# A change to a kernel

A Trainium2 kernel in Tile for eight cores. Each change is traced through the code before it is run; then its result is given, and at the end why.

## The inputs

From the reference program:

~~~python
kernel_name = 'mk_prb_d1_jaxref_r8_fab4a4'
_drawn_inputs = setup_float32
def setup_float32(seed: int=0):
    np.random.seed(seed)
    _w = jnp.asarray
    def _L0_attn_setup():
        import jax, jax.numpy as jnp
        import numpy as np
        EPS = 1e-08
        GROUPS = 128
        def log_g(x):
            return jnp.where(x >= 0, jnp.log(jax.nn.relu(x) + 0.5 + EPS), -jax.nn.softplus(-x) + EPS)
        def grouped_linear(x, W):
            B, S, D = x.shape
            G = W.shape[0]
            xg = x.reshape(B, S, G, D // G)
            y = jnp.einsum('bsgi,goi->bsgo', xg, W)
            return y.reshape(B, S, -1)
        def parallel_scan_log(log_coeffs, log_values):
            a_star = jnp.cumsum(log_coeffs + EPS, axis=1)
            log_h0_plus_b_star = jax.lax.cumlogsumexp(log_values - a_star, axis=1)
            return jnp.exp(a_star + log_h0_plus_b_star)
        key = jax.random.key(0)
        k_x, k_f, k_i, k_h = jax.random.split(key, 4)
        B, S, D, H = (4, 1024, 128, 128)
        din_g, dout_g = (D // GROUPS, H // GROUPS)
        fan_in = din_g
        bound = 1.0 / np.sqrt(fan_in)
        x_t = jax.random.normal(k_x, (B, S, D), dtype=jnp.float32)
        Wf = jax.random.uniform(k_f, (GROUPS, dout_g, din_g), jnp.float32, -bound, bound)
        Wi = jax.random.uniform(k_i, (GROUPS, dout_g, din_g), jnp.float32, -bound, bound)
        Wh = jax.random.uniform(k_h, (GROUPS, dout_g, din_g), jnp.float32, -bound, bound)
        return {'x_t': x_t, 'Wf': Wf, 'Wi': Wi, 'Wh': Wh}
    _L0_attn_in = _L0_attn_setup()
    def _L0_ffn_setup():
        import jax, jax.numpy as jnp
        import numpy as np
        TOP_K = 2
        key = jax.random.key(0)
        ks = jax.random.split(key, 5)
        B, T, D, F, E = (4, 256, 128, 512, 8)
        s = 0.02
        return {'x': jax.random.normal(ks[0], (B, T, D), jnp.float32), 'gate_w': jax.random.normal(ks[1], (D, E), jnp.float32) * s, 'w1': jax.random.normal(ks[2], (E, D, F), jnp.float32) * s, 'w3': jax.random.normal(ks[3], (E, D, F), jnp.float32) * s, 'w2': jax.random.normal(ks[4], (E, F, D), jnp.float32) * s}
    _L0_ffn_in = _L0_ffn_setup()
    _d = {'L0_attn_x_t': _L0_attn_in['x_t'], 'L0_attn_Wf': _L0_attn_in['Wf'], 'L0_attn_Wi': _L0_attn_in['Wi'], 'L0_attn_Wh': _L0_attn_in['Wh'], 'L0_ffn_gate_w': _L0_ffn_in['gate_w'], 'L0_ffn_w1': _L0_ffn_in['w1'], 'L0_ffn_w3': _L0_ffn_in['w3'], 'L0_ffn_w2': _L0_ffn_in['w2']}
    _x0 = _d['L0_attn_x_t']
    _d['L0_attn_x_t'] = jax.random.normal(jax.random.fold_in(jax.random.key(0), 1), (8, 256, 128), dtype=_x0.dtype)
    del _x0
    return _d
def setup_float32(seed=0):
    import zlib
    import numpy as np
    out = dict(_drawn_inputs(seed))
    spreads = {}
    factors = {'L0_ffn_gate_w': 8.0,
     'L0_ffn_w1': 8.0,
     'L0_ffn_w3': 8.0,
     'L0_ffn_w2': 8.0,
     'L0_attn_Wf': 6.197,
     'L0_attn_Wi': 5.353}
    for name, (base, spread) in spreads.items():
        noise = np.random.default_rng([zlib.crc32(name.encode()), seed]).standard_normal(out[name].shape)
        drawn = base * np.exp(spread * noise) if base else spread * noise
        out[name] = jnp.asarray(drawn.astype(out[name].dtype))
    for name, factor in factors.items():
        out[name] = (out[name] * factor).astype(out[name].dtype)
    return out
def setup_inputs():
    return {k: jnp.asarray(v).astype(jnp.bfloat16) for k, v in setup_float32(0).items()}
~~~

## The kernel

This version passes the check below.

~~~python
import concourse.bass as bass
import concourse.tile as tile
from concourse import mybir
from concourse import replica_groups as rg
from concourse.libnrt import PhysicalAddress
FP32 = mybir.dt.float32
BF16 = mybir.dt.bfloat16
ALU = mybir.AluOpType
ACTF = mybir.ActivationFunctionType
AX = mybir.AxisListType
ET = mybir.EngineType
B, S, D, E, F = 8, 256, 128, 8, 512
LN_EPS = 1e-5
EPS = 1e-8
C = 96
def input_shard_spec():
    return {"L0_attn_x_t": (("core_a", "core_b", "hbm"), None, None)}
def kernel(tc, ins, outs):
    nc = tc.nc
    with (
        tc.tile_pool(name="const", bufs=1) as cp,
        tc.tile_pool(name="work", bufs=1) as wp,
        tc.tile_pool(name="rot", bufs=4) as rp,
        tc.tile_pool(name="ps_m", bufs=2, space=bass.MemoryType.PSUM) as ps_m,
        tc.tile_pool(name="ps_1", bufs=2, space=bass.MemoryType.PSUM) as ps_1,
        tc.tile_pool(name="ps_3", bufs=2, space=bass.MemoryType.PSUM) as ps_3,
        tc.tile_pool(name="ps_y", bufs=1, space=bass.MemoryType.PSUM) as ps_y,
        tc.tile_pool(name="ps_o", bufs=1, space=bass.MemoryType.PSUM) as ps_o,
    ):
        body(tc, nc, ins, outs[0], cp, wp, rp, ps_m, ps_1, ps_3, ps_y, ps_o)
def body(tc, nc, ins, out, cp, wp, rp, ps_m, ps_1, ps_3, ps_y, ps_o):
    x = ins["L0_attn_x_t"]
    V, A, G, T = nc.vector, nc.scalar, nc.gpsimd, nc.tensor
    ordered = tc.manual_schedule(engines={ET.PE, ET.Activation, ET.DVE, ET.Pool, ET.SP})
    ordered.__enter__()
    x_sb = cp.tile([128, 2, D], BF16, name="x_sb")
    nc.sync.dma_start(out=x_sb[:], in_=x[0].rearrange("(p j) d -> p j d", j=2))
    g_sb = cp.tile([128, E], BF16, name="g_sb")
    A.dma_start(out=g_sb[:], in_=ins["L0_ffn_gate_w"][:, :])
    A.preload_act_table_set("natural_log_exp_and_others")
    wb = cp.tile([128, 2], BF16, name="wb")
    wa = cp.tile([128, 4], FP32, name="wa")
    wn = cp.tile([128, 1], FP32, name="wn")
    A.dma_start(out=wb[:, 0:1], in_=ins["L0_attn_Wf"].rearrange("g o i -> g (o i)"))
    nc.sync.dma_start(out=wb[:, 1:2], in_=ins["L0_attn_Wi"].rearrange("g o i -> g (o i)"))
    G.dma_start(out=wa[:, 2:3], in_=ins["L0_attn_Wh"].rearrange("g o i -> g (o i)"))
    w1 = cp.tile([128, E, F], BF16, name="w1")
    w3 = cp.tile([128, E, F], BF16, name="w3")
    w2 = cp.tile([128, E, 4, D], BF16, name="w2")
    for e0 in range(0, E, 2):
        sl = slice(e0, e0 + 2)
        nc.sync.dma_start(out=w1[:, sl, :], in_=ins["L0_ffn_w1"][sl].rearrange("e d f -> d e f"))
        nc.sync.dma_start(out=w3[:, sl, :], in_=ins["L0_ffn_w3"][sl].rearrange("e d f -> d e f"))
        nc.sync.dma_start(
            out=w2[:, sl, :, :], in_=ins["L0_ffn_w2"][sl].rearrange("e (p c) d -> p e c d", c=4)
        )
    warm = cp.tile([128, 512], BF16, name="warm")
    V.memset(warm[:], 0.0)
    ones = cp.tile([128, 128], BF16, name="ones")
    V.memset(ones[:], 1.0)
    eps_c = cp.tile([128, 1], FP32, name="eps_c")
    V.memset(eps_c[:], LN_EPS)
    rep = cp.tile([128, 2, 8], FP32, name="rep")
    V.memset(rep[:], 3.0e38)
    every = cp.tile([128, 8, S], BF16, name="every")
    V.memset(every[:], 0.0)
    ident = cp.tile([128, 128], BF16, name="ident")
    G.memset(ident[:], 0.0)
    G.affine_select(
        out=ident[:], in_=ident[:], compare_op=ALU.not_equal, fill=1.0,
        base=0, pattern=[[-1, 128]], channel_multiplier=1,
    )
    upper = cp.tile([128, 128], BF16, name="upper")
    G.affine_select(
        out=upper[:], in_=ones[:], compare_op=ALU.is_ge, fill=0.0,
        base=0, pattern=[[1, 128]], channel_multiplier=-1,
    )
    slot_i = cp.tile([128, C], mybir.dt.int32, name="slot_i")
    G.iota(slot_i[:], pattern=[[1, C]], base=1, channel_multiplier=0)
    slot = cp.tile([128, C], BF16, name="slot")
    G.tensor_copy(out=slot[:], in_=slot_i[:])
    cc_cm = tc.collective(
        replica_groups=[list(range(8))], shared_outs=[every[:]], sems=1
    )
    cc = cc_cm.__enter__()
    def warmup(k, w=512):
        wps = ps_1.tile([128, 512], FP32, name="wps", tag="h1")
        for _ in range(k):
            T.matmul(wps[:, :w], lhsT=warm[:, :128], rhs=warm[:, :w], start=True, stop=True)
    warmup(4)
    st = wp.tile([128, 2, 6], FP32, name="st")
    mv = wp.tile([128, 2, 2], FP32, name="mv")
    for j in range(2):
        V.bn_stats(out=st[:, j, :], in_=x_sb[:, j, :])
    for j in range(2):
        V.bn_aggr(out=mv[:, j, :], in_=st[:, j, :])
    xT_ps = ps_m.tile([128, 2, 128], BF16, name="xT_ps", tag="m")
    for j in range(2):
        T.transpose(xT_ps[:, j, :], x_sb[:, j, :], ident[:])
    lg_ps = ps_m.tile([128, 3, E], FP32, name="lg_ps", tag="m")
    T.matmul(lg_ps[:, 2, :], lhsT=ones[:], rhs=g_sb[:], start=True, stop=True)
    o_ps = ps_o.tile([128, 2, D], FP32, name="o_ps")
    T.matmul(o_ps[:], lhsT=ident[:], rhs=x_sb[:], start=True, stop=False, skip_group_check=True)
    warmup(1)
    warmup(1, 192)
    xT = wp.tile([128, 2, 128], BF16, name="xT")
    A.copy(out=xT[:], in_=xT_ps[:])
    gc = wp.tile([128, E], FP32, name="gc")
    V.scalar_tensor_tensor(
        out=gc[:], in0=lg_ps[:, 2, :], scalar=-1.0 / D, in1=g_sb[:], op0=ALU.mult, op1=ALU.add
    )
    rstd = wp.tile([128, 2], FP32, name="rstd")
    lnv = wp.tile([128, 2], FP32, name="lnv")
    A.activation(out=lnv[:], in_=mv[:, :, 1], func=ACTF.Ln, bias=eps_c[:])
    A.activation(out=rstd[:], in_=lnv[:], func=ACTF.Exp, scale=-0.5)
    G.tensor_copy(out=wa[:, 0:2], in_=wb[:])
    G.tensor_scalar(out=wn[:], in0=wa[:, 2:3], scalar1=-1.0, scalar2=None, op0=ALU.mult)
    G.tensor_scalar(out=wa[:, 3:4], in0=wa[:, 2:3], scalar1=0.5, scalar2=None, op0=ALU.mult)
    gh = wp.tile([128, E], BF16, name="gh")
    V.tensor_copy(out=gh[:], in_=gc[:])
    gl = wp.tile([128, E], BF16, name="gl")
    V.tensor_tensor(out=gl[:], in0=gc[:], in1=gh[:], op=ALU.subtract)
    for j in range(2):
        T.matmul(lg_ps[:, j, :], lhsT=xT[:, j, :], rhs=gh[:], start=True, stop=False)
        T.matmul(lg_ps[:, j, :], lhsT=xT[:, j, :], rhs=gl[:], start=False, stop=True)
    warmup(1, 320)
    xn = wp.tile([128, 2, D], BF16, name="xn")
    xnT_ps = ps_m.tile([128, 2, 128], BF16, name="xnT_ps", tag="m")
    for j in range(2):
        V.tensor_scalar(
            out=xn[:, j, :], in0=x_sb[:, j, :], scalar1=mv[:, j, 0:1],
            scalar2=rstd[:, j : j + 1], op0=ALU.subtract, op1=ALU.mult,
        )
        T.transpose(xnT_ps[:, j, :], xn[:, j, :], ident[:])
    warmup(4)
    z = lg_ps[:, 0:2, :]
    t8 = wp.tile([128, 2, 8], FP32, name="t8")
    for j in range(2):
        V.max(out=t8[:, j, :], in_=z[:, j, :])
    V.tensor_copy(out=rep[:, :, 0:2], in_=t8[:, :, 0:2])
    ar = wp.tile([128, 2, E], FP32, name="ar")
    V.tensor_tensor(
        out=ar[:], in0=z, in1=t8[:, :, 0:1].to_broadcast([128, 2, E]), op=ALU.subtract
    )
    xnT = wp.tile([128, 2, 128], BF16, name="xnT")
    V.tensor_copy(out=xnT[:], in_=xnT_ps[:])
    xa = xnT[:].rearrange("d j p -> d (j p)")
    V.tensor_tensor(
        out=ar[:], in0=ar[:], in1=rstd[:].unsqueeze(2).to_broadcast([128, 2, E]), op=ALU.mult
    )
    ex = wp.tile([128, 2, E], FP32, name="ex")
    A.activation(out=ex[:], in_=ar[:], func=ACTF.Exp)
    ab = wp.tile([128, 2, S], FP32, name="ab")
    for k in range(2):
        V.tensor_scalar(
            out=ab[:, k, :], in0=xa, scalar1=wa[:, k : k + 1], scalar2=-40.0,
            op0=ALU.mult, op1=ALU.max,
        )
        A.activation(out=ab[:, k, :], in_=ab[:, k, :], func=ACTF.Exp, scale=-1.0)
    uu = wp.tile([128, 2, S], FP32, name="uu")
    for k in range(2):
        G.tensor_scalar(
            out=uu[:, k, :], in0=xa, scalar1=wa[:, k : k + 1], scalar2=-40.0,
            op0=ALU.mult, op1=ALU.min,
        )
    G.tensor_tensor(out=uu[:, 0, :], in0=uu[:, 0, :], in1=uu[:, 1, :], op=ALU.subtract)
    zr = wp.tile([128, 2, E], FP32, name="zr")
    for j in range(2):
        V.match_replace(
            out=zr[:, j, :], in_to_replace=rep[:, j, :], in_values=z[:, j, :], imm_value=3.0e38
        )
    A.activation(out=ab[:], in_=ab[:], func=ACTF.Ln, bias=1.0)
    A.preload_act_table_set("silu_and_others")
    pairs = lambda ap: ap.rearrange("p j (g k) -> p g j k", k=2)
    mk = wp.tile([128, 4, 2, 2], BF16, name="mk")
    V.tensor_tensor(out=mk[:], in0=pairs(zr[:]), in1=pairs(z), op=ALU.is_gt)
    pos_ps = ps_m.tile([128, 24], FP32, name="pos_ps", tag="m")
    pv = pos_ps[:, 0:16].rearrange("p (g j k) -> p g j k", g=4, j=2)
    nv = pos_ps[:, 16:24].rearrange("p (g k) -> p g k", g=4)
    T.matmul(pv[:, :, 0, :], lhsT=upper[:], rhs=mk[:, :, 0, :], start=True, stop=True)
    T.matmul(pv[:, :, 1, :], lhsT=upper[:], rhs=mk[:, :, 1, :], start=True, stop=False)
    T.matmul(pv[:, :, 1, :], lhsT=ones[:], rhs=mk[:, :, 0, :], start=False, stop=True)
    for j in range(2):
        T.matmul(nv, lhsT=ones[:], rhs=mk[:, :, j, :], start=j == 0, stop=j == 1)
    warmup(2)
    posm = wp.tile([128, 16, 2], BF16, name="posm")
    V.tensor_tensor(
        out=posm[:], in0=pos_ps[:, 0:16].unsqueeze(2).to_broadcast([128, 16, 2]),
        in1=mk[:].rearrange("p g j k -> p (g j k)").unsqueeze(2).to_broadcast([128, 16, 2]),
        op=ALU.mult,
    )
    P = wp.tile([128, 4, 2, 2, C], BF16, name="P")
    Pw = wp.tile([128, 4, 2, 2, C], BF16, name="Pw")
    wi = wp.tile([128, 16, 2], BF16, name="wi")
    slots = slot[:].rearrange("p (s d) -> p s d", d=2).unsqueeze(1).to_broadcast([128, 4, C // 2, 2])
    def per_slot(t, g):
        return t[:, g].rearrange("p j k (s d) -> p (j k) s d", d=2)
    def per_token(t, g):
        return t[:, 4 * g : 4 * g + 4, :].unsqueeze(2).to_broadcast([128, 4, C // 2, 2])
    def choose(g):
        V.tensor_tensor(out=per_slot(P, g), in0=slots, in1=per_token(posm, g), op=ALU.is_equal)
    def weigh(g, eng):
        eng.tensor_tensor(
            out=per_slot(Pw, g), in0=per_slot(P, g), in1=per_token(wi, g), op=ALU.mult
        )
    xg = wp.tile([128, E, C], BF16, name="xg")
    PT = wp.tile([128, E, 2, 128], BF16, name="PT")
    xg_pss, PT_pss = {}, {}
    def gather(g, pool, tag):
        xg_ps = xg_pss[g] = pool.tile([128, 2, C], FP32, name="xg_ps", tag=tag)
        for j in range(2):
            T.matmul(xg_ps[:], lhsT=xn[:, j, :], rhs=P[:, g, j], start=j == 0, stop=j == 1)
    def gather_out(g, eng, k0=0, k1=2):
        (eng.copy if eng is A else eng.tensor_copy)(
            out=xg[:, 2 * g + k0 : 2 * g + k1, :], in_=xg_pss[g][:, k0:k1, :]
        )
    def flip(g):
        PT_ps = PT_pss[g] = ps_m.tile([128, 2, 2, 128], BF16, name="PT_ps", tag="m")
        for k in range(2):
            for j in range(2):
                T.transpose(PT_ps[:C, k, j, :], Pw[:, g, j, k, :], ident[:])
    def flip_out(g, eng):
        (eng.copy if eng is A else eng.tensor_copy)(
            out=PT[:C, 2 * g : 2 * g + 2], in_=PT_pss[g][:C]
        )
    h1s, h3s, s1s, hhs = {}, {}, {}, {}
    y_all = ps_y.tile([128, 4, D], FP32, name="y_all")
    def mm1(e):
        h1 = h1s[e] = ps_1.tile([128, 4, C], FP32, name="h1", tag="h1")
        for c in range(4):
            T.matmul(h1[:, c, :], lhsT=w1[:, e, c::4], rhs=xg[:, e, :], start=True, stop=True)
    def mm3(e):
        h3 = h3s[e] = ps_3.tile([128, 4, C], FP32, name="h3", tag="h3")
        for c in range(4):
            T.matmul(h3[:, c, :], lhsT=w3[:, e, c::4], rhs=xg[:, e, :], start=True, stop=True)
    def silu(e):
        s1 = s1s[e] = rp.tile([128, 4, C], BF16, name="s1", tag="s1")
        A.activation(out=s1[:], in_=h1s[e][:], func=ACTF.Silu)
    def mult(e):
        hh = hhs[e] = rp.tile([128, 4, C], BF16, name="hh", tag="hh")
        V.tensor_tensor(out=hh[:], in0=s1s[e][:], in1=h3s[e][:], op=ALU.mult)
    def mm2(e):
        for c in range(4):
            T.matmul(
                y_all[:C, e % 4, :], lhsT=hhs[e][:, c, :], rhs=w2[:, e, c, :],
                start=c == 0, stop=c == 3, skip_group_check=True,
            )
    y_sb = wp.tile([128, E, D], BF16, name="y_sb")
    def y_out(e):
        A.copy(out=y_sb[:C, e, :], in_=y_all[:C, e % 4, :])
    def scatter(e):
        for j in range(2):
            T.matmul(
                o_ps[:, j, :], lhsT=PT[:C, e, j, :], rhs=y_sb[:C, e, :], start=False,
                stop=False, skip_group_check=True,
            )
    cnt = wp.tile([128, 1], FP32, name="cnt")
    cnt_i = wp.tile([128, 1], mybir.dt.int32, name="cnt_i")
    exm = wp.tile([128, 4, 2, 2], FP32, name="exm")
    den = wp.tile([128, 2], FP32, name="den")
    rden = wp.tile([128, 2], FP32, name="rden")
    V.reduce_max(out=cnt[:], in_=nv, axis=AX.XY)
    choose(0)
    gather(0, ps_3, "h3")
    V.tensor_copy(out=cnt_i[:], in_=cnt[:])
    choose(1)
    gather(1, ps_3, "h3")
    gather_out(0, V, 0, 1)
    V.tensor_tensor(out=exm[:], in0=pairs(ex[:]), in1=mk[:], op=ALU.mult)
    gather_out(0, V, 1, 2)
    V.reduce_sum(out=den[:], in_=exm[:].rearrange("p g j k -> p j g k"), axis=AX.XY)
    gather_out(1, V)
    V.reciprocal(out=rden[:], in_=den[:])
    for j in range(2):
        V.tensor_scalar(
            out=wi[:].rearrange("p (g j k) d -> p g j k d", g=4, j=2)[:, :, j],
            in0=exm[:, :, j, :].unsqueeze(3).to_broadcast([128, 4, 2, 2]),
            scalar1=rden[:, j : j + 1], scalar2=None, op0=ALU.mult,
        )
    n_max = nc.values_load(cnt_i[0:1, 0:1])
    with tc.If(n_max > C):
        posq = wp.tile([128, 2, E], FP32, name="posq")
        wiq = wp.tile([128, 2, E], FP32, name="wiq")
        p1 = wp.tile([128, 2, 2, C], BF16, name="p1")
        un = lambda t: t[:, :, 0].rearrange("p (g j k) -> p g j k", g=4, j=2)
        G.tensor_copy(out=pairs(posq[:]), in_=un(posm))
        G.tensor_copy(out=pairs(wiq[:]), in_=un(wi))
        with tc.For_i(1, -(-S // C)) as _:
            G.tensor_scalar(out=posq[:], in0=posq[:], scalar1=-float(C), scalar2=None, op0=ALU.add)
            with tc.For_i(0, E) as e:
                ee = bass.ds(e, 1)
                for j in range(2):
                    G.tensor_scalar(
                        out=p1[:, 0, j, :], in0=slot[:], scalar1=posq[:, j, ee], scalar2=None,
                        op0=ALU.is_equal,
                    )
                    G.tensor_scalar(
                        out=p1[:, 1, j, :], in0=p1[:, 0, j, :], scalar1=wiq[:, j, ee],
                        scalar2=None, op0=ALU.mult,
                    )
                q_ps = y_all[:, 1, :C]
                for j in range(2):
                    T.matmul(
                        q_ps, lhsT=xn[:, j, :], rhs=p1[:, 0, j, :], start=j == 0, stop=j == 1
                    )
                xq = rp.tile([128, C], BF16, name="xq", tag="xq")
                A.copy(out=xq[:], in_=q_ps)
                q1 = ps_1.tile([128, 4, C], FP32, name="q1", tag="h1")
                q3 = ps_3.tile([128, 4, C], FP32, name="q3", tag="h3")
                for w, q in ((w1, q1), (w3, q3)):
                    for c in range(4):
                        T.matmul(
                            q[:, c, :], lhsT=w[:, ee, c::4].rearrange("d o f -> d (o f)"),
                            rhs=xq[:], start=True, stop=True,
                        )
                sq = rp.tile([128, 4, C], FP32, name="sq", tag="sq")
                A.activation(out=sq[:], in_=q1[:], func=ACTF.Silu)
                vq = rp.tile([128, 4, C], FP32, name="vq", tag="vq")
                A.copy(out=vq[:], in_=q3[:])
                hq = rp.tile([128, 4, C], BF16, name="hq", tag="hq")
                G.tensor_tensor(out=hq[:], in0=sq[:], in1=vq[:], op=ALU.mult)
                for c in range(4):
                    T.matmul(
                        y_all[:C, 0, :], lhsT=hq[:, c, :],
                        rhs=w2[:, ee, c, :].rearrange("p o d -> p (o d)"),
                        start=c == 0, stop=c == 3, skip_group_check=True,
                    )
                yq = rp.tile([128, D], BF16, name="yq", tag="y")
                A.copy(out=yq[:C], in_=y_all[:C, 0, :])
                t_ps = ps_m.tile([128, 2, 128], BF16, name="t_ps", tag="m")
                for j in range(2):
                    T.transpose(t_ps[:C, j, :], p1[:, 1, j, :], ident[:])
                tq = rp.tile([128, 2, 128], BF16, name="tq", tag="tq")
                A.copy(out=tq[:C], in_=t_ps[:C])
                for j in range(2):
                    T.matmul(
                        o_ps[:, j, :], lhsT=tq[:C, j, :], rhs=yq[:C], start=False,
                        stop=False, skip_group_check=True,
                    )
    th = wp.tile([128, 2, S], FP32, name="th")
    tt = wp.tile([128, 2, S], FP32, name="tt")
    hm = wp.tile([128, S], FP32, name="hm")
    t1 = wp.tile([128, S], FP32, name="t1")
    fs = wp.tile([128, 128, 2], FP32, name="fs")
    vs = wp.tile([128, 128, 2], FP32, name="vs")
    hs = wp.tile([128, S], BF16, name="hs")
    e1 = 1.0 + EPS
    jp = lambda ap: ap.rearrange("d (j p) -> d p j", j=2)
    def attention(step):
        if step == 1:
            G.tensor_tensor(out=tt[:, 0, :], in0=ab[:, 0, :], in1=ab[:, 1, :], op=ALU.subtract)
            G.tensor_tensor(out=tt[:, 0, :], in0=tt[:, 0, :], in1=uu[:, 0, :], op=ALU.subtract)
        if step == 2:
            A.activation(out=tt[:, 1, :], in_=xa, func=ACTF.Relu, scale=wn[:])
            A.activation(out=hm[:], in_=xa, func=ACTF.Relu, scale=wa[:, 3:4])
        if step == 3:
            A.activation(out=th[:, 0, :], in_=tt[:, 0, :], func=ACTF.Tanh, scale=0.5)
            A.activation(out=th[:, 1, :], in_=tt[:, 1, :], func=ACTF.Tanh, scale=-0.5)
        if step == 4:
            V.tensor_scalar(out=t1[:], in0=th[:, 0, :], scalar1=1.0, scalar2=None, op0=ALU.add)
            V.scalar_tensor_tensor(
                out=hm[:], in0=th[:, 1, :], scalar=0.25, in1=hm[:], op0=ALU.mult, op1=ALU.add
            )
            V.tensor_scalar(
                out=fs[:], in0=jp(th[:, 0, :]), scalar1=-0.5 * e1, scalar2=0.5 * e1,
                op0=ALU.mult, op1=ALU.add,
            )
        if step == 5:
            V.scalar_tensor_tensor(
                out=vs[:], in0=jp(hm[:]), scalar=0.25 * (1.0 + 2 * EPS), in1=jp(t1[:]),
                op0=ALU.add, op1=ALU.mult,
            )
        if step == 6:
            V.tensor_tensor_scan(
                out=hs[:], data0=fs[:].rearrange("d p j -> d (p j)"),
                data1=vs[:].rearrange("d p j -> d (p j)"), initial=0.0,
                op0=ALU.mult, op1=ALU.add,
            )
        if step == 7:
            for j in range(2):
                T.matmul(
                    o_ps[:, j, :], lhsT=hs[:, j::2], rhs=ident[:], start=False, stop=False,
                    skip_group_check=True,
                )
    mm1(0)
    mm3(0)
    silu(0)
    weigh(0, V)
    mm1(1)
    mm3(1)
    silu(1)
    attention(1)
    for e in range(E):
        if e > 0:
            y_out(e - 1)
        mult(e)
        if e < 2:
            choose(2 + e)
        if e in (1, 2, 3):
            weigh(e, G)
        if e + 2 < E:
            mm1(e + 2)
            silu(e + 2)
        if e == 0:
            gather(2, ps_m, "m")
            gather_out(2, A)
            attention(2)
        if e == 1:
            flip(0)
            flip_out(0, V)
        if e == 2:
            attention(3)
            flip(1)
            flip_out(1, A)
            scatter(0)
        if e == 3:
            scatter(1)
            flip(2)
            flip_out(2, V)
        if e == 4:
            flip(3)
            flip_out(3, A)
        if e > 3:
            scatter(e - 2)
        mm2(e)
        if e + 2 < E:
            mm3(e + 2)
        if e == 1:
            gather(3, ps_m, "m")
            gather_out(3, A)
        if e == 3:
            attention(4)
        if e == 4:
            attention(5)
        if e == 5:
            attention(6)
            attention(7)
    y_out(E - 1)
    scatter(E - 2)
    scatter(E - 1)
    ordered.__exit__(None, None, None)
    fin = wp.tile([128, 2, D], BF16, name="fin")
    V.tensor_copy(out=fin[:], in_=o_ps[:])
    nc.sync.dma_start(out=out[0].rearrange("(p j) d -> p j d", j=2), in_=fin[:])
    fin2 = fin[:].rearrange("p j d -> p (j d)")
    for arm in tc.SwitchCoreId([ET.Pool], n=128):
        r = arm.logical % 8
        base = arm.logical - r
        here = arm.pa.phys
        dst = rg.logical_to_physical_core_id(base, arm.node_id_4)
        if r != 0:
            pa = PhysicalAddress.from_phys(dst)
            cc.remote_dma(
                every[:, r, :], fin2, remote_sem=cc.sems[0], pid=pa.pnc,
                routing_id=pa.rid, dma_engine_mask=rg.get_dma_mask_from_physical(here, dst),
            )
        else:
            cc.wait_entry_barrier(synchronizes=[])
            total = sum(
                bin(rg.get_dma_mask_from_physical(
                    rg.logical_to_physical_core_id(base + q, arm.node_id_4), here)).count("1")
                for q in range(1, 8)
            )
            cc.wait_inc(cc.sems[0], total, acquire=[every[:]])
    cc_cm.__exit__(None, None, None)
    nc.sync.dma_start(
        out=out[1:8].rearrange("r (p j) d -> p r (j d)", j=2), in_=every[:, 1:8, :]
    )
~~~

## The check

Each version is built for the chip and then run in the instruction-level simulator with its race detector on. The run must end, and the outputs must be finite and agree with the reference within bounds. A version can fail by a data race, a semaphore race, a deadlock, NaN or inf, wrong values, a read of memory that it has not written, or a refusal by the build. The simulator fills memory that was never written with NaN and refuses most reads of bytes that still belong to an earlier tile. Tile gives a tile its slot at its first write; tiles of one tag take their slots in the order in which the code first writes them, while other ready work may be reordered; a deadlock over slots is found when the kernel is built.

## Change 1, to the kernel above

~~~diff
--- before.py
+++ after.py
@@ -183,6 +183,11 @@
     for j in range(2):
         T.matmul(nv, lhsT=ones[:], rhs=mk[:, :, j, :], start=j == 0, stop=j == 1)
     warmup(2)
+    exm = wp.tile([128, 4, 2, 2], FP32, name="exm")
+    den = wp.tile([128, 2], FP32, name="den")
+    rden = wp.tile([128, 2], FP32, name="rden")
+    V.tensor_tensor(out=exm[:], in0=pairs(ex[:]), in1=mk[:], op=ALU.mult)
+    V.reduce_sum(out=den[:], in_=exm[:].rearrange("p g j k -> p j g k"), axis=AX.XY)
     posm = wp.tile([128, 16, 2], BF16, name="posm")
     V.tensor_tensor(
         out=posm[:], in0=pos_ps[:, 0:16].unsqueeze(2).to_broadcast([128, 16, 2]),
@@ -254,29 +259,23 @@
                 o_ps[:, j, :], lhsT=PT[:C, e, j, :], rhs=y_sb[:C, e, :], start=False,
                 stop=False, skip_group_check=True,
             )
-    cnt = wp.tile([128, 1], FP32, name="cnt")
     cnt_i = wp.tile([128, 1], mybir.dt.int32, name="cnt_i")
-    exm = wp.tile([128, 4, 2, 2], FP32, name="exm")
-    den = wp.tile([128, 2], FP32, name="den")
-    rden = wp.tile([128, 2], FP32, name="rden")
-    V.reduce_max(out=cnt[:], in_=nv, axis=AX.XY)
+    V.reduce_max(out=cnt_i[:], in_=nv, axis=AX.XY)
     choose(0)
     gather(0, ps_3, "h3")
-    V.tensor_copy(out=cnt_i[:], in_=cnt[:])
+    V.reciprocal(out=rden[:], in_=den[:])
     choose(1)
     gather(1, ps_3, "h3")
     gather_out(0, V, 0, 1)
-    V.tensor_tensor(out=exm[:], in0=pairs(ex[:]), in1=mk[:], op=ALU.mult)
-    gather_out(0, V, 1, 2)
-    V.reduce_sum(out=den[:], in_=exm[:].rearrange("p g j k -> p j g k"), axis=AX.XY)
-    gather_out(1, V)
-    V.reciprocal(out=rden[:], in_=den[:])
     for j in range(2):
         V.tensor_scalar(
             out=wi[:].rearrange("p (g j k) d -> p g j k d", g=4, j=2)[:, :, j],
             in0=exm[:, :, j, :].unsqueeze(3).to_broadcast([128, 4, 2, 2]),
             scalar1=rden[:, j : j + 1], scalar2=None, op0=ALU.mult,
         )
+    gather_out(0, V, 1, 2)
+    gather_out(1, V)
+    choose(2)
     n_max = nc.values_load(cnt_i[0:1, 0:1])
     with tc.If(n_max > C):
         posq = wp.tile([128, 2, E], FP32, name="posq")
@@ -350,8 +349,9 @@
         if step == 1:
             G.tensor_tensor(out=tt[:, 0, :], in0=ab[:, 0, :], in1=ab[:, 1, :], op=ALU.subtract)
             G.tensor_tensor(out=tt[:, 0, :], in0=tt[:, 0, :], in1=uu[:, 0, :], op=ALU.subtract)
+        if step == 0:
+            A.activation(out=tt[:, 1, :], in_=xa, func=ACTF.Relu, scale=wn[:])
         if step == 2:
-            A.activation(out=tt[:, 1, :], in_=xa, func=ACTF.Relu, scale=wn[:])
             A.activation(out=hm[:], in_=xa, func=ACTF.Relu, scale=wa[:, 3:4])
         if step == 3:
             A.activation(out=th[:, 0, :], in_=tt[:, 0, :], func=ACTF.Tanh, scale=0.5)
@@ -385,56 +385,55 @@
     mm1(0)
     mm3(0)
     silu(0)
-    weigh(0, V)
     mm1(1)
     mm3(1)
     silu(1)
+    attention(0)
+    gather(2, ps_m, "m")
+    weigh(0, G)
     attention(1)
     for e in range(E):
         if e > 0:
             y_out(e - 1)
         mult(e)
-        if e < 2:
-            choose(2 + e)
-        if e in (1, 2, 3):
-            weigh(e, G)
+        if e == 0:
+            choose(3)
+            for g in (1, 2, 3):
+                weigh(g, G)
+        if e == 2:
+            attention(2)
+        if e == 3:
+            attention(3)
         if e + 2 < E:
             mm1(e + 2)
             silu(e + 2)
         if e == 0:
-            gather(2, ps_m, "m")
             gather_out(2, A)
-            attention(2)
         if e == 1:
             flip(0)
-            flip_out(0, V)
-        if e == 2:
-            attention(3)
-            flip(1)
-            flip_out(1, A)
-            scatter(0)
-        if e == 3:
-            scatter(1)
-            flip(2)
-            flip_out(2, V)
-        if e == 4:
-            flip(3)
-            flip_out(3, A)
-        if e > 3:
+            gather(3, ps_m, "m")
+        if e in (3, 4, 5):
+            flip(e - 2)
+        if e > 1:
             scatter(e - 2)
+        if e == 7:
+            attention(7)
         mm2(e)
         if e + 2 < E:
             mm3(e + 2)
         if e == 1:
-            gather(3, ps_m, "m")
             gather_out(3, A)
+            flip_out(0, V)
         if e == 3:
+            flip_out(1, A)
+        if e == 4:
+            flip_out(2, V)
             attention(4)
-        if e == 4:
+        if e == 5:
             attention(5)
-        if e == 5:
+            flip_out(3, A)
+        if e == 6:
             attention(6)
-            attention(7)
     y_out(E - 1)
     scatter(E - 2)
     scatter(E - 1)
~~~

### Trace

1. The diff by hunk.
- Hunk 1: `exm`, `den`, `rden` are allocated earlier; the product and `reduce_sum` into `den` move before `posm` on V.
- Hunk 2: `cnt` goes; `reduce_max` writes `cnt_i` (int32) straight from `nv` in PSUM. `reciprocal` moves between `choose(0)` and `choose(1)`; the `wi` writes move between the two halves of `gather_out(0, V)`; `choose(2)` moves ahead of the `If`.
- Hunk 3: `attention(0)` is a new step holding the Relu into `tt[:, 1, :]`; step 2 keeps only `hm`.
- Hunk 4: `weigh(0)` moves to G, `gather(2)` moves before the loop (tag "m"), and `choose(3)`, weigh 1 to 3, flips, flip_outs, scatters and attention steps get new trips.

2. Early `exm`. It reads `ex[:]` and `mk`. `ex` is written by `A.activation(out=ex[:], in_=ar[:], func=ACTF.Exp)`, which A issues before the `ab` work; `ar` comes from V earlier still. `mk` is written by V above. Does V waiting on A here block anything A needs first? A's `ex` needs only `ar`, which V has already issued. `exm` is [128,4,2,2] and `pairs(ex[:])` is the same shape. `den` is fp32, as before.

3. The int32 maximum: `V.reduce_max(out=cnt_i[:], in_=nv, axis=AX.XY)`. Is an int32 output from a PSUM fp32 input legal? The output is in SBUF, so the PSUM write-dtype rule does not apply; the one tensor input from PSUM is allowed. The Trainium skill's Vector engine page says compute is fp32 inside and integers are exact below 2^24; counts reach at most 256. The output is [128,1], as `cnt` was. A maximum adds nothing up, so no sum is kept in a narrow type. Whether the builder has a dtype check on a maximum is not in the printed lines. `values_load(cnt_i[0:1, 0:1])` still reads an int32 tile written under that name, and `cnt` has no reader left.

4. The V order before the `If`: `reduce_max`, `choose(0)`, `reciprocal`, `choose(1)`, half of `gather_out(0)`, two `wi` writes, the other half, `gather_out(1)`, `choose(2)`. `rden` is written before `wi` reads it, and `den` before `rden`. Both halves of `xg_pss[0]` are read before the `If` takes tag "h3" for `q3`, so `q3` finds its slot released. `choose(2)` needs `posm` and `slots` only; the `If` body writes `posq`, `wiq`, `p1`, not `P`. `wi` is written before `G.tensor_copy(out=pairs(wiq[:]), in_=un(wi))`.

5. Tag "m", two slots, in code order: xT_ps, lg_ps, xnT_ps, pos_ps, t_ps in the `If`, xg 2, PT 0, xg 3, PT 1, PT 2, PT 3.
- xg 2 needs pos_ps finished: its readers `posm` and `reduce_max` are issued on V before the `If`.
- PT 0 needs t_ps finished, which ends inside the `If`.
- xg 3 at e=1 needs `gather_out(2, A)`, issued at e=0 after `silu(2)`; `silu(2)` needs `mm1(2)`, earlier on PE.
- PT 1 at e=3 needs `flip_out(0, V)`, issued at e=1.
- PT 2 at e=4 needs `gather_out(3, A)`, issued at e=1.
- PT 3 at e=5 needs `flip_out(1, A)`, issued at e=3.
Every release is issued in an earlier trip than the claim that needs it, so the slot chain has no cycle.

6. Trip e=0 with engine queues. Before it, PE runs mm1(0), mm3(0), mm1(1), mm3(1), gather(2); A runs silu(0), silu(1), Relu; G runs weigh(0), then the two subtractions. V runs mult(0), choose(3). G then runs weigh 1, 2, 3; weigh 3 waits for choose(3). V waits on nothing from G here. PE runs mm1(2), which needs silu(0) for its "h1" slot, then mm2(0), which needs mult(0), then mm3(2), whose "h3" slot is freed by mult(0). Closed without a ring.

7. Trip e=1: A y_out(0) needs mm2(0). V mult(1). PE mm1(3), flip(0), gather(3), mm2(1), mm3(3). flip(0) reads `Pw[:, 0]`, now from G's weigh(0): its inputs P[0] and `wi` predate the `If`. gather(3) reads P[3], chosen on V at e=0. A then issues gather_out(3) after silu(3), V issues flip_out(0) after mult(1). Could mult(1) wait on something behind flip(0)? It reads s1(1) and h3(1), both produced before the loop. No.

8. Does each scatter find PT and y_sb? scatter(0) at e=2: flip_out(0) at e=1, y_out(0) at e=1. scatter(1) at e=3 uses the same PT group and y_out(1) of e=2. scatter(2) at e=4: flip(1) and flip_out(1) at e=3, y_out(2) at e=3. scatter(3) at e=5. scatter(4) at e=6: flip_out(2, V) at e=4, y_out(4) at e=5. scatter(5) at e=7. scatter(6) and scatter(7) after the loop: flip_out(3, A) at e=5, y_out(7) after mm2(7). All eight appear once.

9. xg supply: mm1(4) at e=2 reads xg[4], written by gather_out(2, A) at e=0; mm1(6) at e=4 reads xg[6], written by gather_out(3, A) at e=1. y_all: mm2(4) reuses slice 0 after y_out(0). Each mm2 is four consecutive matmuls, so a new start cannot clear the bits of an open group in that bank; the Trainium skill's PSUM page says a start clears bits and keeps data, which protects slices still to be copied.

10. Attention. Step 0 writes `tt[:, 1, :]` from `xa` and `wn`, both earlier. Step 1 on G writes `tt[:, 0, :]`. Step 2 (hm) is at e=2, step 3 (Tanh) at e=3 on A, step 4 at e=4, step 5 at e=5, step 6 at e=6, step 7 at e=7. `attention(4)` stands under `if e == 4`, after flip_out(2, V), so th and hm exist. Step 7 reads `hs` from the scan at e=6 and adds into o_ps with `start=False`. V's scan needs no later PE work, so PE may wait there. Step 7 is called once, before `fin` reads o_ps.

11. Does o_ps keep its bits? The one start is the identity matmul; no other start writes its bank, as ps_o holds it alone. Moving additions among trips changes only fp32 summing order.

12. G legality: weigh(0) on G has bf16 SBUF operands of the same form as weigh 1 to 3, no PSUM. Relu stays on A between Silu calls; the functions used are the same ones. Collective and final DMAs are untouched.

13. Weighing: every moved read has its writer earlier, tag "m" is released one trip or more before it is claimed, and no queue ring appears. The riskiest new access is the int32 `reduce_max` from PSUM, supported by the fp32 compute and the SBUF destination; a builder refusal there is the only remaining doubt. The forecast is a pass.

Verdict before the run: it passes the check (chance of passing: 85 in 100).

### Result

The version passed the check.

## Why change 1 passed

A near version read memory that it had not written, or went out of bounds:

~~~text
concourse.bass_interp.WorkerFailure: Worker process crashed during simulation: 1 (exit code 1), 2 (exit code 1), 3 (exit code 1), 4 (exit code 1), 5 (exit code 1), 6 (exit code 1), 7 (exit code 1), 8 (exit code 1)
Worker 1 raised RuntimeError: Attempt to read data for sbuf tensor P_267 (id: 44) accessed memory that's uninitialized
(The other workers' errors are in this exception's `raised`, and on stderr.)
~~~

From that version to this one:

~~~diff
--- before.py
+++ after.py
@@ -393,6 +393,4 @@
     weigh(0, G)
     attention(1)
-    for g in (1, 2, 3):
-        weigh(g, G)
     for e in range(E):
         if e > 0:
@@ -401,4 +399,6 @@
         if e == 0:
             choose(3)
+            for g in (1, 2, 3):
+                weigh(g, G)
         if e == 2:
             attention(2)
~~~

The weakest place is the fourth group of `P`. In the passing version `choose(3)`, the only writer of `P[:, 3]`, moves from trip `e == 1` of the loop to `e == 0`, while the G products of groups 1 to 3, which read `P` through `per_slot(P, g)`, are gathered into `for g in (1, 2, 3):`.

The near version ran that loop before `for e in range(E):`, so `weigh(3, G)` was written ahead of `choose(3)`. Groups 0, 1 and 2 were already written by `choose(0)`, `choose(1)` and `choose(2)` before the `If`; group 3 was not. The message, "sbuf tensor P_267 ... accessed memory that's uninitialized", names the tile but not the pair. The reader is `weigh(3, G)`: it is the only read of `P[:, 3]` written before its writer, and the lines that differ do nothing but move its loop behind `choose(3)`.

In this version the same loop stands directly after `choose(3)` under `if e == 0:`. The read then follows the write in code order, and the G instruction waits for V's comparison. `gather(3, ps_m, "m")` at `e == 1` and `flip(3)` at `e == 5` come later still.

The deciding rule comes from the code order and the message: for a read, a dependency on a write is drawn only if the code has already made that write. A read placed first has none to wait for.

On a chip. No chip run of this version is shown, and a pass in the simulator leaves that open.

The trace in hindsight. The forecast was right. Step 6 decided it: `choose(3)` on V comes before weigh 1, 2, 3 on G and "weigh 3 waits for choose(3)".

Step 5, "Every release is issued in an earlier trip than the claim that needs it", and step 13, "released one trip or more before it is claimed", are false. xg 2 is claimed by `gather(2, ps_m, "m")` before the loop, and its releases, `posm` and `reduce_max`, stand before the `If`; no trip lies between. PT 0's release, the copy from `t_ps`, is inside the `If`. Four of the six later claims fit the words; the chain still has no cycle.

Step 1 is false where it lists the scatters among the calls that "get new trips". Before and after the change `scatter(0)` to `scatter(5)` stand in trips `e == 2` to `e == 7` and the last two after the loop; only their places inside some trips move. `flip(0)` and `flip_out(0, V)` also keep `e == 1`.

The result settles the open doubt of steps 3 and 13: the int32 `reduce_max` from PSUM was built and accepted.

To carry over. When a change moves both the writer and the reader of one slice of a tile, check group by group that the write stands first in code order, since a loop over several groups may include one not yet written.
